# Two residual pre-norm graph layers: adjacency-masked attention, then adjacency mixing

A Trainium2 kernel in Tile, and a series of changes to it. Each change is traced through the code, then its result is given.

The kernel walks 32 pairs of batch elements, each pair a [128, 2, 2, 512] tile loaded on the sync queue into `xpool` and updated in place until `mix` stores it from the gpsimd queue. For each pair the vector and scalar engines normalise and rectify, the tensor engine transposes, projects, scores, attends, gathers and mixes, and both other engines empty the PSUM banks. Each pair's products with D-by-D matrices use a seven-product block scheme in `winograd`, which accumulates in three banks of `ps_m`. The loop is staggered: trip i loads pair i+3, normalises pair i+2, transposes and projects pair i+1, attends for pair i and mixes pair i-1. Every `work` tag has a single slot, so a new tile waits until all readers of the earlier one are done; semaphores generated from the tile accesses order the engines and the DMAs.

## The reference

~~~python
import numpy as np
import jax
import jax.numpy as jnp
def _softmax(x, axis=-1):
    return jax.nn.softmax(x, axis=axis)
def _gelu(x):
    return jax.nn.gelu(x, approximate=True)
def _silu(x):
    return jax.nn.silu(x)
def _sigmoid(x):
    return jax.nn.sigmoid(x)
def _layernorm(x, axis=-1, eps=1e-5):
    m = jnp.mean(x, axis=axis, keepdims=True)
    v = jnp.var(x, axis=axis, keepdims=True)
    return (x - m) / jnp.sqrt(v + eps)
def _scatter_add(tgt, idx, src, axis=0):
    return tgt.at[idx].add(src)
def _segment_sum(src, seg, n):
    return jax.ops.segment_sum(src, seg, n)
kernel_name = 'mk_adj_preln_d2_adj_512_d2737d'
def setup_inputs(seed: int = 0):
    np.random.seed(seed)
    _w = jnp.asarray
    def _rec_inputs():
        import jax
        import jax.numpy as jnp
        _gk = jax.random.key(seed)
        x = 7.22e-05 + 1 * jax.random.normal(jax.random.fold_in(_gk, 1), (64, 256, 512), jnp.float32)
        _a = jax.random.bernoulli(jax.random.fold_in(_gk, 2), 0.03125, (256, 256))
        _af = _a.astype(jnp.float32)
        adj = _af
        return x, adj
    x, adj = _rec_inputs()
    def _L0_gnn_setup():
        import jax, jax.numpy as jnp
        import numpy as np
        B, N, D = (8, 2048, 512)
        key = jax.random.key(seed)
        k1, k2, k3, k4, k5 = jax.random.split(key, 5)
        neuron_states = jax.random.normal(k1, (B, N, D), dtype=jnp.float32)
        adjacency = jax.random.randint(k2, (N, N), 0, 2).astype(jnp.float32)
        scale = 1.0 / np.sqrt(D)
        Wq = jax.random.normal(k3, (D, D), dtype=jnp.float32) * scale
        Wk = jax.random.normal(k4, (D, D), dtype=jnp.float32) * scale
        Wv = jax.random.normal(k5, (D, D), dtype=jnp.float32) * scale
        return {'neuron_states': neuron_states, 'adjacency': adjacency, 'Wq': Wq, 'Wk': Wk, 'Wv': Wv}
    _L0_gnn_all = _L0_gnn_setup()
    _L0_gnn_in = {k: v for k, v in _L0_gnn_all.items() if k in ('Wq', 'Wk', 'Wv', )}
    del _L0_gnn_all
    def _L1_gnn_setup():
        import jax, jax.numpy as jnp
        import numpy as np
        B, N, D, O = (8, 4096, 512, 512)
        key = jax.random.key(seed)
        k1, k2, k3, k4 = jax.random.split(key, 4)
        x = jax.random.normal(k1, (B, N, D), dtype=jnp.float32)
        adj = jax.random.uniform(k2, (N, N), dtype=jnp.float32)
        weight = jax.random.normal(k3, (D, O), dtype=jnp.float32) * 0.02
        bias = jax.random.normal(k4, (O,), dtype=jnp.float32) * 0.02
        return {'x': x, 'adj': adj, 'weight': weight, 'bias': bias}
    _L1_gnn_all = _L1_gnn_setup()
    _L1_gnn_in = {k: v for k, v in _L1_gnn_all.items() if k in ('weight', 'bias', )}
    del _L1_gnn_all
    return {
        "x": x,
        "adj": adj,
        "L0_gnn_Wq": _L0_gnn_in["Wq"],
        "L0_gnn_Wk": _L0_gnn_in["Wk"],
        "L0_gnn_Wv": _L0_gnn_in["Wv"],
        "L1_gnn_weight": _L1_gnn_in["weight"],
        "L1_gnn_bias": _L1_gnn_in["bias"],
    }
def reference(x, adj, L0_gnn_Wq, L0_gnn_Wk, L0_gnn_Wv, L1_gnn_weight, L1_gnn_bias):
    import jax
    import jax.numpy as jnp
    def _L0_gnn_ref(neuron_states, adjacency, Wq, Wk, Wv):
        import jax, jax.numpy as jnp
        import numpy as np
        B, N, D = (8, 2048, 512)
        q = jnp.einsum('bnd,ed->bne', neuron_states, Wq)
        k = jnp.einsum('bnd,ed->bne', neuron_states, Wk)
        v = jnp.einsum('bnd,ed->bne', neuron_states, Wv)
        rel = jnp.einsum('bnd,bmd->bnm', q, k)
        rel = adjacency.T[None, :, :] * rel
        rel = rel / jnp.linalg.norm(rel, axis=2, keepdims=True)
        return jnp.einsum('bnm,bmd->bnd', rel, v)
    def _L1_gnn_ref(x, adj, weight, bias):
        import jax, jax.numpy as jnp
        import numpy as np
        B, N, D, O = (8, 4096, 512, 512)
        y = jnp.einsum('nm,bmd->bnd', adj, x)
        out = jnp.einsum('bnd,do->bno', y, weight) + bias
        return out
    h = jnp.maximum(_layernorm(x, axis=-1), 0.0)
    x = x + _L0_gnn_ref(h, adj, L0_gnn_Wq, L0_gnn_Wk, L0_gnn_Wv)
    h = jnp.maximum(_layernorm(x, axis=-1), 0.0)
    x = x + _L1_gnn_ref(h, adj, L1_gnn_weight, L1_gnn_bias)
    return x
~~~

## The kernel

This version passes the check below.

~~~python
from contextlib import ExitStack
import concourse.bass as bass
import concourse.tile as tile
from concourse import mybir
from concourse.bass import ts
from concourse.masks import make_identity
from concourse._compat import with_exitstack
F32 = mybir.dt.float32
AF = mybir.ActivationFunctionType
ALU = mybir.AluOpType
EPS = 1e-5
@with_exitstack
def kernel_body(
    ctx: ExitStack,
    tc: tile.TileContext,
    x: bass.AP,
    adj: bass.AP,
    wq: bass.AP,
    wk: bass.AP,
    wv: bass.AP,
    weight: bass.AP,
    bias: bass.AP,
    out: bass.AP,
):
    nc = tc.nc
    P = 128
    B, N, D = x.shape
    DC = D // P
    NC = N // P
    NB = 2
    TC = NB * NC
    T = NB * N
    NP = B // NB
    HD = D // 2
    HT_ = T // 2
    HC = DC // 2
    xs = x.rearrange("(i b) (c p) d -> i p b c d", b=NB, p=P)
    outs = out.rearrange("(i b) (c p) d -> i p b c d", b=NB, p=P)
    const = ctx.enter_context(tc.tile_pool(name="const", bufs=1))
    xpool = ctx.enter_context(tc.tile_pool(name="xpool", bufs=5))
    work = ctx.enter_context(tc.tile_pool(name="work", bufs=1))
    small = ctx.enter_context(tc.tile_pool(name="small", bufs=3))
    ps_t = ctx.enter_context(tc.tile_pool(name="ps_t", bufs=1, space=bass.MemoryType.PSUM))
    ps_m = ctx.enter_context(tc.tile_pool(name="ps_m", bufs=6, space=bass.MemoryType.PSUM))
    ps_n = ctx.enter_context(tc.tile_pool(name="ps_n", bufs=1, space=bass.MemoryType.PSUM))
    X, H, HT, HS, G, V, R, H2, Y, YS = ({} for _ in range(10))
    def load(i):
        X[i] = xpool.tile([P, NB, NC, D], F32, tag="x", name=f"x_{i}")
        nc.sync.dma_start(out=X[i], in_=xs[i])
    load(0)
    ident = const.tile([P, P], F32, name="ident")
    make_identity(nc, ident)
    ones = const.tile([P, 1], F32, name="ones")
    nc.gpsimd.memset(ones, 1.0)
    wq_sb = work.tile([P, DC, D], F32, tag="g", name="wq_sb")
    wk_sb = work.tile([P, DC, D], F32, tag="v", name="wk_sb")
    wv_sb = work.tile([P, DC, D], F32, tag="yt", name="wv_sb")
    nc.scalar.dma_start(out=wq_sb, in_=wq.rearrange("(c p) d -> p c d", p=P))
    nc.scalar.dma_start(out=wk_sb, in_=wk.rearrange("(c p) d -> p c d", p=P))
    nc.scalar.dma_start(out=wv_sb, in_=wv.rearrange("(c p) d -> p c d", p=P))
    adj_sb = const.tile([P, NC, N], F32, name="adj_sb")
    nc.gpsimd.dma_start(out=adj_sb, in_=adj.rearrange("(c p) n -> p c n", p=P))
    w_sb = const.tile([P, DC, D], F32, name="w_sb")
    nc.gpsimd.dma_start(out=w_sb, in_=weight.rearrange("(c p) d -> p c d", p=P))
    bias_bc = const.tile([P, D], F32, name="bias_bc")
    nc.gpsimd.dma_start(
        out=bias_bc, in_=bass.AP(tensor=bias.tensor, offset=bias.offset, ap=[[0, P], [1, D]])
    )
    def flat(t):
        return t.rearrange("p b c d -> p (b c) d")
    def right_operands(w, name):
        def blk(j, k):
            return w[:, j * HC : (j + 1) * HC, k * HD : (k + 1) * HD]
        t = [const.tile([P, HC, HD], F32, name=f"{name}_t{n}") for n in range(1, 5)]
        nc.vector.tensor_sub(t[0], blk(0, 1), blk(0, 0))
        nc.vector.tensor_sub(t[1], blk(1, 1), t[0])
        nc.vector.tensor_sub(t[2], blk(1, 1), blk(0, 1))
        nc.vector.tensor_sub(t[3], blk(1, 0), t[1])
        return {1: blk(0, 0), 2: blk(1, 0), 3: blk(1, 1), 4: t[3], 5: t[0], 6: t[1], 7: t[2]}
    def left_blocks(at):
        return lambda i, j: at[:, j * HC : (j + 1) * HC, i]
    def left_sums(at, tag, i):
        s = work.tile([P, 4, HC, HT_], F32, tag=tag, name=f"{tag}_{i}")
        a = left_blocks(at)
        nc.vector.tensor_add(s[:, 0], a(1, 0), a(1, 1))
        nc.vector.tensor_sub(s[:, 1], s[:, 0], a(0, 0))
        nc.vector.tensor_sub(s[:, 2], a(0, 0), a(1, 0))
        nc.vector.tensor_sub(s[:, 3], a(0, 1), s[:, 1])
        return s
    def left_operands(at, s):
        a = left_blocks(at)
        return {1: a(0, 0), 2: a(0, 1), 3: s[:, 3], 4: a(1, 1), 5: s[:, 0], 6: s[:, 1], 7: s[:, 2]}
    def winograd(product, take):
        bank_a = ps_m.tile([P, 512], F32, tag="pm", name="bank_a")
        bank_c = ps_m.tile([P, 512], F32, tag="pm", name="bank_c")
        bank_b = ps_m.tile([P, 512], F32, tag="pm", name="bank_b")
        product(bank_a, 1, True)
        take(0, 0, bank_a, True)
        product(bank_c, 5, True)
        take(1, 1, bank_c, True)
        product(bank_a, 6, False)
        take(0, 1, bank_a, True)
        product(bank_c, 3, False)
        take(0, 1, bank_c, False)
        product(bank_a, 7, False)
        take(1, 1, bank_a, False)
        product(bank_b, 2, True)
        take(0, 0, bank_b, False)
        product(bank_a, 4, False)
        take(1, 0, bank_a, True)
    def product_tokens_moving(left, right):
        def product(bank, n, start):
            for e in range(HC):
                for d in range(HC):
                    nc.tensor.matmul(
                        bank[:, e * HT_ : (e + 1) * HT_], right[n][:, d, ts(e, P)], left[n][:, d, :],
                        start=(start and e == 0 and d == 0), stop=(d == HC - 1),
                        skip_group_check=True,
                    )
        return product
    def product_weights_moving(left, right):
        def product(bank, n, start):
            for b in range(NB):
                for d in range(HC):
                    nc.tensor.matmul(
                        bank[:, b * HD : (b + 1) * HD], left[n][:, d, ts(b, P)], right[n][:, d, :],
                        start=(start and b == 0 and d == 0), stop=(d == HC - 1),
                        skip_group_check=True,
                    )
        return product
    def norm_relu(dst, src):
        st = small.tile([P, TC, 6], F32, tag="st", name="st")
        mv = small.tile([P, TC, 2], F32, tag="mv", name="mv")
        rs = small.tile([P, TC], F32, tag="rs", name="rs")
        nb = small.tile([P, TC], F32, tag="nb", name="nb")
        for c in range(TC):
            nc.vector.bn_stats(st[:, c, :], src[:, c, :])
            nc.vector.bn_aggr(mv[:, c, :], st[:, c, :])
        nc.vector.tensor_scalar(rs, mv[:, :, 1], 0.0, EPS, op0=ALU.max, op1=ALU.add)
        nc.scalar.activation(rs, rs, AF.Sqrt)
        nc.vector.reciprocal(rs, rs)
        nc.vector.scalar_tensor_tensor(nb, mv[:, :, 0], -1.0, rs, op0=ALU.mult, op1=ALU.mult)
        for c in range(TC):
            nc.scalar.activation(
                dst[:, c, :], src[:, c, :], AF.Relu, bias=nb[:, c : c + 1], scale=rs[:, c : c + 1]
            )
    def ln0(i):
        H[i] = work.tile([P, TC, D], F32, tag="h", name=f"h_{i}")
        norm_relu(H[i], flat(X[i]))
    def transposes(i):
        h = H.pop(i)
        HT[i] = work.tile([P, DC, NC, NB * P], F32, tag="ht", name=f"ht_{i}")
        for d in range(DC):
            pt = ps_t.tile([P, T], F32, tag="pt", name="pt")
            for half in range(NC):
                for b in range(NB):
                    nc.tensor.transpose(
                        pt[:, ts(half * NB + b, P)], h[:, b * NC + half, ts(d, P)], ident
                    )
            nc.scalar.copy(HT[i][:, d].rearrange("p h t -> p (h t)"), pt)
        HS[i] = left_sums(HT[i], "hs", i)
    def project_g(i):
        G[i] = work.tile([P, DC, NC, HT_], F32, tag="g", name=f"g_{i}")
        def take(t, k, bank, first):
            dst = G[i][:, k * HC : (k + 1) * HC, t, :]
            src = bank.rearrange("p (e t) -> p e t", e=HC)
            if first:
                nc.scalar.copy(dst, src)
            else:
                nc.vector.tensor_add(dst, src, dst)
        winograd(product_tokens_moving(left_operands(HT[i], HS[i]), m_right), take)
    def project_v(i):
        V[i] = work.tile([P, NB, NC, D], F32, tag="v", name=f"v_{i}")
        def take(t, k, bank, first):
            dst = V[i][:, :, t, k * HD : (k + 1) * HD]
            src = bank.rearrange("p (b e) -> p b e", b=NB)
            if first:
                nc.scalar.copy(dst, src)
            else:
                nc.vector.tensor_add(dst, src, dst)
        winograd(product_weights_moving(left_operands(HT[i], HS.pop(i)), wv_right), take)
    def scores(i):
        ht, g = HT.pop(i), G.pop(i).rearrange("p e h (b n) -> p e h b n", b=NB)
        rel = work.tile([P, NB, NC, N], F32, tag="rel", name=f"rel_{i}")
        sq = work.tile([P, NB, NC, N], F32, tag="sq", name=f"sq_{i}")
        for b in range(NB):
            pm = ps_m.tile([P, NC, N], F32, tag="pm", name="prel")
            for m in range(NC):
                for e in range(DC):
                    nc.tensor.matmul(
                        pm[:, m, :], ht[:, e, m, ts(b, P)], g[:, e, :, b, :],
                        start=(e == 0), stop=(e == DC - 1),
                    )
            nc.vector.tensor_mul(rel[:, b], pm, adj_sb)
            nc.scalar.activation(sq[:, b], rel[:, b], AF.Square)
        R[i] = (rel, sq)
    def attend(i):
        (rel, sq), v, xt = R.pop(i), flat(V.pop(i)), flat(X[i])
        pu = []
        for b in range(NB):
            for n in range(NC):
                pm = ps_m.tile([P, 512], F32, tag="pm", name="pu")
                for m in range(NC):
                    nc.tensor.matmul(
                        pm[:, :D], rel[:, b, m, ts(n, P)], v[:, b * NC + m, :],
                        start=(m == 0), stop=(m == NC - 1),
                    )
                pu.append(pm)
        pn = ps_n.tile([P, TC], F32, tag="pn", name="pn")
        for b in range(NB):
            for n in range(NC):
                c = b * NC + n
                for m in range(NC):
                    nc.tensor.matmul(
                        pn[:, c : c + 1], sq[:, b, m, ts(n, P)], ones,
                        start=(m == 0), stop=(m == NC - 1),
                    )
        rn = small.tile([P, TC], F32, tag="rn", name="rn")
        nc.scalar.activation(rn, pn, AF.Sqrt)
        nc.vector.reciprocal(rn, rn)
        for c in range(TC):
            nc.vector.scalar_tensor_tensor(
                xt[:, c, :], pu[c][:, :D], rn[:, c : c + 1], xt[:, c, :],
                op0=ALU.mult, op1=ALU.add,
            )
    def ln1(i):
        H2[i] = work.tile([P, TC, D], F32, tag="h2", name=f"h2_{i}")
        xt = flat(X[i])
        norm_relu(H2[i], xt)
        for c in range(TC):
            nc.gpsimd.tensor_tensor(xt[:, c, :], xt[:, c, :], bias_bc, ALU.add)
    def gather(i):
        h2 = H2.pop(i)
        Y[i] = work.tile([P, DC, NC, NB, P], F32, tag="yt", name=f"yt_{i}")
        for b in range(NB):
            for d0 in range(0, DC, 2):
                pm = ps_m.tile([P, 2, N], F32, tag="pm", name="py")
                for d in range(2):
                    for m in range(NC):
                        nc.tensor.matmul(
                            pm[:, d, :], h2[:, b * NC + m, ts(d0 + d, P)], adjt_sb[:, m, :],
                            start=(m == 0), stop=(m == NC - 1),
                        )
                nc.scalar.copy(
                    Y[i][:, d0 : d0 + 2, :, b, :], pm.rearrange("p d (h n) -> p d h n", h=NC)
                )
        Y[i] = Y[i].rearrange("p d h b n -> p d h (b n)")
    def gather_sums(i):
        YS[i] = left_sums(Y[i], "ys", i)
    def mix(i):
        xt = X.pop(i)
        def take(t, k, bank, first):
            dst = xt[:, :, t, k * HD : (k + 1) * HD]
            nc.vector.tensor_add(dst, bank.rearrange("p (b e) -> p b e", b=NB), dst)
        winograd(product_weights_moving(left_operands(Y.pop(i), YS.pop(i)), w_right), take)
        nc.gpsimd.dma_start(out=outs[i], in_=xt)
    m_sb = const.tile([P, DC, D], F32, name="m_sb")
    for d in range(DC):
        pm = ps_m.tile([P, 512], F32, tag="pm", name="pw")
        for e in range(DC):
            nc.tensor.matmul(
                pm[:, :D], wq_sb[:, e, ts(d, P)], wk_sb[:, e, :],
                start=(e == 0), stop=(e == DC - 1),
            )
        nc.scalar.copy(m_sb[:, d, :], pm[:, :D])
    m_right = right_operands(m_sb, "m")
    wvt_sb = const.tile([P, DC, D], F32, name="wvt_sb")
    for d in range(DC):
        pt = ps_m.tile([P, 512], F32, tag="pm", name="ptw")
        for e in range(DC):
            nc.tensor.transpose(pt[:, ts(e, P)], wv_sb[:, e, ts(d, P)], ident)
        nc.scalar.copy(wvt_sb[:, d, :], pt[:, :D])
    wv_right = right_operands(wvt_sb, "wv")
    adjt_sb = const.tile([P, NC, N], F32, name="adjt_sb")
    pt = ps_m.tile([P, 512], F32, tag="pm", name="pta")
    for m in range(NC):
        for n in range(NC):
            nc.tensor.transpose(pt[:, m * N + n * P : m * N + (n + 1) * P], adj_sb[:, n, ts(m, P)], ident)
    nc.scalar.copy(adjt_sb, pt[:, : NC * N].rearrange("p (m n) -> p m n", m=NC))
    w_right = right_operands(w_sb, "w")
    ln0(0)
    for j in (1, 2):
        if j < NP:
            load(j)
    transposes(0)
    project_g(0)
    project_v(0)
    if NP > 1:
        ln0(1)
    for i in range(NP):
        nxt = i + 1 < NP
        if i + 3 < NP:
            load(i + 3)
        scores(i)
        if i > 0:
            gather_sums(i - 1)
        if nxt:
            transposes(i + 1)
        if i > 0:
            mix(i - 1)
        attend(i)
        if nxt:
            project_g(i + 1)
        ln1(i)
        if nxt:
            project_v(i + 1)
        if i + 2 < NP:
            ln0(i + 2)
        gather(i)
    gather_sums(NP - 1)
    mix(NP - 1)
_INS = ["x", "adj", "L0_gnn_Wq", "L0_gnn_Wk", "L0_gnn_Wv", "L1_gnn_weight", "L1_gnn_bias"]
_OUTS = [((64, 256, 512), "float32")]
def kernel(**inputs):
    import numpy as _np
    import concourse.bacc as _bacc
    import concourse.tile as _tile
    from concourse import mybir as _mybir
    from concourse.bass_utils import run_bass_kernel_spmd as _run
    nc = _bacc.Bacc("TRN2", target_bir_lowering=False, num_devices=1)
    arrays, args = {}, []
    for name in _INS:
        a = _np.ascontiguousarray(inputs[name])
        arrays[f"in_{name}_dram"] = a
        args.append(nc.dram_tensor(f"in_{name}_dram", a.shape, _mybir.dt.from_np(a.dtype), kind="ExternalInput").ap())
    for i, (shape, dtype) in enumerate(_OUTS):
        dt = _mybir.dt.from_np(_np.dtype(dtype))
        args.append(nc.dram_tensor(f"out_{i}_dram", shape, dt, kind="ExternalOutput").ap())
    with _tile.TileContext(nc) as tc:
        kernel_body(tc, *args)
    r = _run(nc, [arrays], core_ids=[0])
    got = tuple(r.results[0][f"out_{i}_dram"] for i in range(len(_OUTS)))
    return got[0]
~~~

## The check

Each version is built for the chip and then run in the instruction-level simulator with its race detector on. The run must end, and the outputs must be finite and agree with the reference within bounds. A version can fail by a data race (a PSUM bank conflict among them), a semaphore race, a deadlock, NaN or inf, wrong values, a read of memory that it has not written, or a refusal by the build. The simulator fills memory that was never written with NaN and refuses most reads of bytes that still belong to an earlier tile. Tile gives a tile its slot at its first write; tiles of one tag take their slots in the order in which the code first writes them, while other ready work may be reordered; a deadlock over slots is found when the kernel is built.

## Change 1, to the kernel above

~~~diff
--- before.py
+++ after.py
@@ -6,6 +6,8 @@
 from concourse.masks import make_identity
 from concourse._compat import with_exitstack
 F32 = mybir.dt.float32
+F32R = mybir.dt.float32r
+I32 = mybir.dt.int32
 AF = mybir.ActivationFunctionType
 ALU = mybir.AluOpType
 EPS = 1e-5
@@ -45,7 +47,8 @@
     ps_n = ctx.enter_context(tc.tile_pool(name="ps_n", bufs=1, space=bass.MemoryType.PSUM))
     X, H, HT, HS, G, V, R, H2, Y, YS = ({} for _ in range(10))
     def load(i):
-        X[i] = xpool.tile([P, NB, NC, D], F32, tag="x", name=f"x_{i}")
+        pool, tag = (const, "x_first") if i == 0 else (xpool, "x")
+        X[i] = pool.tile([P, NB, NC, D], F32, tag=tag, name=f"x_{i}")
         nc.sync.dma_start(out=X[i], in_=xs[i])
     load(0)
     ident = const.tile([P, P], F32, name="ident")
@@ -128,7 +131,7 @@
                         skip_group_check=True,
                     )
         return product
-    def norm_relu(dst, src):
+    def norm_relu(dst, src, split=None):
         st = small.tile([P, TC, 6], F32, tag="st", name="st")
         mv = small.tile([P, TC, 2], F32, tag="mv", name="mv")
         rs = small.tile([P, TC], F32, tag="rs", name="rs")
@@ -144,8 +147,12 @@
             nc.scalar.activation(
                 dst[:, c, :], src[:, c, :], AF.Relu, bias=nb[:, c : c + 1], scale=rs[:, c : c + 1]
             )
+            if split is not None:
+                nc.scalar.copy(split[:, 0, c, :], dst[:, c, :])
+                nc.vector.tensor_sub(split[:, 1, c, :], dst[:, c, :], split[:, 0, c, :].bitcast(F32))
     def ln0(i):
-        H[i] = work.tile([P, TC, D], F32, tag="h", name=f"h_{i}")
+        pool, tag = (const, "h_first") if i == 0 else (work, "h")
+        H[i] = pool.tile([P, TC, D], F32, tag=tag, name=f"h_{i}")
         norm_relu(H[i], flat(X[i]))
     def transposes(i):
         h = H.pop(i)
@@ -223,23 +230,32 @@
                 xt[:, c, :], pu[c][:, :D], rn[:, c : c + 1], xt[:, c, :],
                 op0=ALU.mult, op1=ALU.add,
             )
-    def ln1(i):
-        H2[i] = work.tile([P, TC, D], F32, tag="h2", name=f"h2_{i}")
+    def ln1(i, exact):
+        h2 = work.tile([P, TC, D], F32, tag="h2", name=f"h2_{i}")
         xt = flat(X[i])
-        norm_relu(H2[i], xt)
+        if exact:
+            H2[i] = work.tile([P, 2, TC, D], F32R, tag="h2s", name=f"h2s_{i}")
+            norm_relu(h2, xt, split=H2[i])
+        else:
+            H2[i] = h2
+            norm_relu(h2, xt)
         for c in range(TC):
             nc.gpsimd.tensor_tensor(xt[:, c, :], xt[:, c, :], bias_bc, ALU.add)
-    def gather(i):
+    def gather(i, exact):
         h2 = H2.pop(i)
+        if exact:
+            terms = [(h2[:, s], adjt_r[:, m, :], m) for m in range(NC) for s in range(2)]
+        else:
+            terms = [(h2, adjt_sb[:, m, :], m) for m in range(NC)]
         Y[i] = work.tile([P, DC, NC, NB, P], F32, tag="yt", name=f"yt_{i}")
         for b in range(NB):
             for d0 in range(0, DC, 2):
                 pm = ps_m.tile([P, 2, N], F32, tag="pm", name="py")
                 for d in range(2):
-                    for m in range(NC):
+                    for n, (left, right, m) in enumerate(terms):
                         nc.tensor.matmul(
-                            pm[:, d, :], h2[:, b * NC + m, ts(d0 + d, P)], adjt_sb[:, m, :],
-                            start=(m == 0), stop=(m == NC - 1),
+                            pm[:, d, :], left[:, b * NC + m, ts(d0 + d, P)], right,
+                            start=(n == 0), stop=(n == len(terms) - 1),
                         )
                 nc.scalar.copy(
                     Y[i][:, d0 : d0 + 2, :, b, :], pm.rearrange("p d (h n) -> p d h n", h=NC)
@@ -278,37 +294,57 @@
             nc.tensor.transpose(pt[:, m * N + n * P : m * N + (n + 1) * P], adj_sb[:, n, ts(m, P)], ident)
     nc.scalar.copy(adjt_sb, pt[:, : NC * N].rearrange("p (m n) -> p m n", m=NC))
     w_right = right_operands(w_sb, "w")
+    adjt_r = const.tile([P, NC, N], F32R, name="adjt_r")
+    nc.vector.tensor_copy(adjt_r, adjt_sb)
+    low = const.tile([P, NC * N], I32, name="low")
+    nc.vector.tensor_single_scalar(
+        low, adj_sb.rearrange("p c n -> p (c n)").bitcast(I32), 0xFFF, op=ALU.bitwise_and
+    )
+    low_max = const.tile([P, 1], F32, name="low_max")
+    nc.vector.tensor_reduce(low_max, low, axis=mybir.AxisListType.X, op=ALU.max)
+    pf = ps_m.tile([P, 512], F32, tag="pm", name="pf")
+    nc.tensor.matmul(pf[0:1, 0:1], low_max, ones, start=True, stop=True)
+    low_any = const.tile([1, 1], I32, name="low_any")
+    nc.vector.tensor_copy(low_any, pf[0:1, 0:1])
     ln0(0)
-    for j in (1, 2):
-        if j < NP:
-            load(j)
-    transposes(0)
-    project_g(0)
-    project_v(0)
-    if NP > 1:
-        ln0(1)
-    for i in range(NP):
-        nxt = i + 1 < NP
-        if i + 3 < NP:
-            load(i + 3)
-        scores(i)
-        if i > 0:
-            gather_sums(i - 1)
-        if nxt:
-            transposes(i + 1)
-        if i > 0:
-            mix(i - 1)
-        attend(i)
-        if nxt:
-            project_g(i + 1)
-        ln1(i)
-        if nxt:
-            project_v(i + 1)
-        if i + 2 < NP:
-            ln0(i + 2)
-        gather(i)
-    gather_sums(NP - 1)
-    mix(NP - 1)
+    def pairs(exact):
+        for j in (1, 2):
+            if j < NP:
+                load(j)
+        transposes(0)
+        project_g(0)
+        project_v(0)
+        if NP > 1:
+            ln0(1)
+        for i in range(NP):
+            nxt = i + 1 < NP
+            if i + 3 < NP:
+                load(i + 3)
+            scores(i)
+            if i > 0:
+                gather_sums(i - 1)
+            if nxt:
+                transposes(i + 1)
+            if i > 0:
+                mix(i - 1)
+            attend(i)
+            if nxt:
+                project_g(i + 1)
+            ln1(i, exact)
+            if nxt:
+                project_v(i + 1)
+            if i + 2 < NP:
+                ln0(i + 2)
+            gather(i, exact)
+        gather_sums(NP - 1)
+        mix(NP - 1)
+    first = X[0], H[0]
+    inexact = nc.values_load(low_any[0:1, 0:1], min_val=0, max_val=P * 0xFFF)
+    with tc.If(inexact > 0) as either:
+        pairs(False)
+    X[0], H[0] = first
+    with either.Else():
+        pairs(True)
 _INS = ["x", "adj", "L0_gnn_Wq", "L0_gnn_Wk", "L0_gnn_Wv", "L1_gnn_weight", "L1_gnn_bias"]
 _OUTS = [((64, 256, 512), "float32")]
 def kernel(**inputs):
~~~

The change adds a runtime `tc.If`/`Else` on adjacency's low mantissa bits, with a float32r gather in the `Else` branch, and gives `x_first` and `h_first` their own tiles. Two things are to be checked: whether every slot that `pairs(False)` needs is free while `first` stays held for `pairs(True)`, and whether `low_any` is zero only when `adjt_r` and the two halves of `h2s` preserve the product.

`load(0)` and `ln0(0)` write tags `x_first` and `h_first` in `const`, used by nothing else, so `ln0(1)` finds the one `h` slot of `work` empty. Later single-slot tiles follow the readers of their predecessors: `transposes(i + 1)` and `project_g(i + 1)` follow `scores(i)`, and `project_v(i + 1)` follows `attend(i)`. `ln0(i + 2)` follows `transposes(i + 1)`, and `scores(i + 1)`, `ln1(i + 1)` and `gather(i + 1)` follow `attend(i)`, `gather(i)` and `mix(i)`. At `load(i + 3)` the `x` tag holds at most pairs i-1 to i+3, five tiles for five slots. These tiles end inside their branch; of the pair tiles only `first` spans both, and one branch executes.

`low` keeps 12 bits per adjacency pattern. `low_max` is at most 4,095, and the matmul with `ones` sums 128 non-negative values, at most 524,160, exact in fp32. So `low_any` is zero exactly when all those bits are clear. The check's adjacency is 0.0 and 1.0 (0x3F800000), one significant bit, which `adjt_r` keeps. `split[:, 0]` holds rounded h and `split[:, 1]` what the rounding dropped. `terms` holds 2 × 2 = 4 matmuls with `start` on the first, so both halves enter the sum.

Verdict: it passes the check.

Result: the version passed the check.

## Change 2, on top of change 1

~~~diff
--- before.py
+++ after.py
@@ -39,7 +39,7 @@
     xs = x.rearrange("(i b) (c p) d -> i p b c d", b=NB, p=P)
     outs = out.rearrange("(i b) (c p) d -> i p b c d", b=NB, p=P)
     const = ctx.enter_context(tc.tile_pool(name="const", bufs=1))
-    xpool = ctx.enter_context(tc.tile_pool(name="xpool", bufs=5))
+    xpool = ctx.enter_context(tc.tile_pool(name="xpool", bufs=4))
     work = ctx.enter_context(tc.tile_pool(name="work", bufs=1))
     small = ctx.enter_context(tc.tile_pool(name="small", bufs=3))
     ps_t = ctx.enter_context(tc.tile_pool(name="ps_t", bufs=1, space=bass.MemoryType.PSUM))
~~~

The change lowers `xpool` from five buffers to four, while the first pair's input remains in `x_first`. Two things are to be checked: whether in each branch the slot that `load(i + 3)` waits for is released by work that does not depend on that load, and whether a reused slot is written only after the `outs` store in `mix` has read it.

In either branch `load(1)` and `load(2)` take two `x` slots, `load(3)` at i = 0 the third and `load(4)` at i = 1 the fourth; pair 0 sits in `x_first`. At i = 2 `load(5)` finds pairs 1 to 4 resident and waits for `X[1]`, last used in `mix(1)` of the same trip. In general `load(i + 3)` waits for `mix(i - 1)` in trip i, while the first reader of pair i+3 is `ln0(i + 3)` in trip i+1. Nothing up to `mix(i - 1)` reads that pair, and `nc.sync` inside the branch issues only loads, so the slot is released.

The last accessor of a pair is `nc.gpsimd.dma_start(out=outs[i], in_=xt)`, and a release depends on every accessor. The Trainium skill's page "DMA: Bandwidth & Descriptors" says that queues do not order two DMAs and that the full completion count does. The reusing load waits for that count, so the store has read the slot. Every store of `pairs(False)` lies inside it, so `pairs(True)` starts with four free slots.

Verdict: it passes the check.

Result: the version passed the check.

## Change 3, on top of change 1

~~~diff
--- before.py
+++ after.py
@@ -47,8 +47,7 @@
     ps_n = ctx.enter_context(tc.tile_pool(name="ps_n", bufs=1, space=bass.MemoryType.PSUM))
     X, H, HT, HS, G, V, R, H2, Y, YS = ({} for _ in range(10))
     def load(i):
-        pool, tag = (const, "x_first") if i == 0 else (xpool, "x")
-        X[i] = pool.tile([P, NB, NC, D], F32, tag=tag, name=f"x_{i}")
+        X[i] = xpool.tile([P, NB, NC, D], F32, tag="x", name=f"x_{i}")
         nc.sync.dma_start(out=X[i], in_=xs[i])
     load(0)
     ident = const.tile([P, P], F32, name="ident")
@@ -151,8 +150,7 @@
                 nc.scalar.copy(split[:, 0, c, :], dst[:, c, :])
                 nc.vector.tensor_sub(split[:, 1, c, :], dst[:, c, :], split[:, 0, c, :].bitcast(F32))
     def ln0(i):
-        pool, tag = (const, "h_first") if i == 0 else (work, "h")
-        H[i] = pool.tile([P, TC, D], F32, tag=tag, name=f"h_{i}")
+        H[i] = work.tile([P, TC, D], F32, tag="h", name=f"h_{i}")
         norm_relu(H[i], flat(X[i]))
     def transposes(i):
         h = H.pop(i)
@@ -307,15 +305,15 @@
     low_any = const.tile([1, 1], I32, name="low_any")
     nc.vector.tensor_copy(low_any, pf[0:1, 0:1])
     ln0(0)
+    for j in (1, 2):
+        if j < NP:
+            load(j)
+    transposes(0)
+    project_g(0)
+    project_v(0)
+    if NP > 1:
+        ln0(1)
     def pairs(exact):
-        for j in (1, 2):
-            if j < NP:
-                load(j)
-        transposes(0)
-        project_g(0)
-        project_v(0)
-        if NP > 1:
-            ln0(1)
         for i in range(NP):
             nxt = i + 1 < NP
             if i + 3 < NP:
@@ -338,11 +336,12 @@
             gather(i, exact)
         gather_sums(NP - 1)
         mix(NP - 1)
-    first = X[0], H[0]
+    begun = [dict(t) for t in (X, H, HT, HS, G, V)]
     inexact = nc.values_load(low_any[0:1, 0:1], min_val=0, max_val=P * 0xFFF)
     with tc.If(inexact > 0) as either:
         pairs(False)
-    X[0], H[0] = first
+    for t, kept in zip((X, H, HT, HS, G, V), begun):
+        t.update(kept)
     with either.Else():
         pairs(True)
 _INS = ["x", "adj", "L0_gnn_Wq", "L0_gnn_Wk", "L0_gnn_Wv", "L1_gnn_weight", "L1_gnn_bias"]
~~~

The change moves the opening loads, transposes, projections and `ln0(1)` ahead of the `If`, returns the first tiles to shared tags, and restores six dictionaries before `Else`. Two things are to be checked: whether `pairs(False)` can obtain the single slots of `h`, `ht`, `hs`, `g` and `v` while `pairs(True)` still reads their tiles, and whether five `xpool` slots suffice with `X[0]` to `X[2]` held for `Else`.

When `begun` is taken, `HT[0]`, `G[0]`, `V[0]` and `H[1]` are in their dictionaries; `H[0]` and `HS[0]` were popped, so `hs` is free. Both branches call `scores(0)`, which reads `HT[0]`, and a release depends on all readers, so `HT[0]` keeps the one `ht` slot until `Else`. In trip 0 of `pairs(False)`, `transposes(1)` fills the single `pt` bank for d = 0, but the `nc.scalar.copy` into `HT[1]` has no `ht` slot. That bank is never emptied, so the `pt` for d = 1 waits. `H[1]` keeps `h`, so `ln0(2)` waits as well. `Else` cannot start before the `If` block ends, the block cannot end without `HT[1]`, and `HT[1]` needs `scores(0)` of `Else`. The circle is closed.

`X[0]` to `X[2]` hold three of the five `x` slots for `Else`, and `load(3)` and `load(4)` take the rest. `load(5)` waits for `X[3]`, released by `mix(3)`, which reads nothing of pair 5. Two slots could alternate, but `mix(3)` lies behind the blocked `transposes(1)`, so this load stays blocked too.

Verdict: it deadlocks.

Result: the version deadlocked.

~~~text
DeadlockException: Deadlock detected!
Tile x_5_867 (needed by I-868, InstDMACopy from kernel.py::51) is waiting for a slot of tag 'x' of pool 'xpool' (bufs=5); all of that tag's slots are held by x_0_76, x_1_209, x_2_211, x_3_357, x_4_590.
Tile pt_390 (needed by I-391, InstMatmult from kernel.py::162) is waiting for a slot of tag 'pt' (without tag= or offset=, a tile's tag is its name) of pool 'ps_t' (bufs=1); all of that tag's slots are held by pt_384.
Tile ht_1_383 (needed by I-389, InstTensorCopy from kernel.py::165) is waiting for a slot of tag 'ht' of pool 'work' (bufs=1); all of that tag's slots are held by ht_0_213.
Tile h_2_544 (needed by I-561, InstActivation from kernel.py::146) is waiting for a slot of tag 'h' of pool 'work' (bufs=1); all of that tag's slots are held by h_1_321.
[cut]
~~~

## Change 4, on top of change 2

~~~diff
--- before.py
+++ after.py
@@ -47,8 +47,7 @@
     ps_n = ctx.enter_context(tc.tile_pool(name="ps_n", bufs=1, space=bass.MemoryType.PSUM))
     X, H, HT, HS, G, V, R, H2, Y, YS = ({} for _ in range(10))
     def load(i):
-        pool, tag = (const, "x_first") if i == 0 else (xpool, "x")
-        X[i] = pool.tile([P, NB, NC, D], F32, tag=tag, name=f"x_{i}")
+        X[i] = xpool.tile([P, NB, NC, D], F32, tag="x", name=f"x_{i}")
         nc.sync.dma_start(out=X[i], in_=xs[i])
     load(0)
     ident = const.tile([P, P], F32, name="ident")
@@ -151,8 +150,7 @@
                 nc.scalar.copy(split[:, 0, c, :], dst[:, c, :])
                 nc.vector.tensor_sub(split[:, 1, c, :], dst[:, c, :], split[:, 0, c, :].bitcast(F32))
     def ln0(i):
-        pool, tag = (const, "h_first") if i == 0 else (work, "h")
-        H[i] = pool.tile([P, TC, D], F32, tag=tag, name=f"h_{i}")
+        H[i] = work.tile([P, TC, D], F32, tag="h", name=f"h_{i}")
         norm_relu(H[i], flat(X[i]))
     def transposes(i):
         h = H.pop(i)
@@ -307,15 +305,15 @@
     low_any = const.tile([1, 1], I32, name="low_any")
     nc.vector.tensor_copy(low_any, pf[0:1, 0:1])
     ln0(0)
+    for j in (1, 2):
+        if j < NP:
+            load(j)
+    transposes(0)
+    project_g(0)
+    project_v(0)
+    if NP > 1:
+        ln0(1)
     def pairs(exact):
-        for j in (1, 2):
-            if j < NP:
-                load(j)
-        transposes(0)
-        project_g(0)
-        project_v(0)
-        if NP > 1:
-            ln0(1)
         for i in range(NP):
             nxt = i + 1 < NP
             if i + 3 < NP:
@@ -338,11 +336,12 @@
             gather(i, exact)
         gather_sums(NP - 1)
         mix(NP - 1)
-    first = X[0], H[0]
+    begun = [dict(t) for t in (X, H, HT, HS, G, V)]
     inexact = nc.values_load(low_any[0:1, 0:1], min_val=0, max_val=P * 0xFFF)
     with tc.If(inexact > 0) as either:
         pairs(False)
-    X[0], H[0] = first
+    for t, kept in zip((X, H, HT, HS, G, V), begun):
+        t.update(kept)
     with either.Else():
         pairs(True)
 _INS = ["x", "adj", "L0_gnn_Wq", "L0_gnn_Wk", "L0_gnn_Wv", "L1_gnn_weight", "L1_gnn_bias"]
~~~

With `xpool` at four buffers, the change moves the opening loads, transposes, projections and `ln0(1)` before the `If`, and returns the first tiles to shared tags. Two things are to be checked: whether `pairs(False)` can obtain the single slots of `h`, `ht`, `hs`, `g` and `v` while `begun` tiles await `Else`, and whether its loads can proceed with `X[0]` to `X[2]` held in `xpool`.

`transposes(0)`, `project_g(0)`, `project_v(0)` and `ln0(1)` now precede the `If`, so `begun` keeps `HT[0]`, `G[0]`, `V[0]` and `H[1]`, each in the single slot of its tag. `hs` is free, since `project_v(0)` popped `HS[0]`. `HT[0]` is read by `scores(0)` in both branches and is released only after the second. In trip 0 of `pairs(False)`, `transposes(1)` fills the one `pt` bank, but its copy needs the `ht` slot. The bank stays full, so the next `pt` waits, and `H[1]` keeps `h` from `ln0(2)`. The `If` block waits for `ht`, `ht` waits for `scores(0)` of `Else`, and `Else` waits for the block to end.

Three of four `x` slots hold `X[0]` to `X[2]` for `Else`, and `load(3)` takes the fourth. `load(4)` needs `mix(3)` to release `X[3]`. That is a second circle: the `pm` tiles of `gather(3)` are first written after those of `project_g(4)`, which needs pair 4. In the code the `ht` circle comes first, in trip 0; `load(4)` belongs to trip 1.

Verdict: it deadlocks.

Result: the version deadlocked.

~~~text
DeadlockException: Deadlock detected!
Tile x_4_590 (needed by I-591, InstDMACopy from kernel.py::51) is waiting for a slot of tag 'x' of pool 'xpool' (bufs=4); all of that tag's slots are held by x_0_76, x_1_209, x_2_211, x_3_357.
Tile pt_390 (needed by I-391, InstMatmult from kernel.py::162) is waiting for a slot of tag 'pt' (without tag= or offset=, a tile's tag is its name) of pool 'ps_t' (bufs=1); all of that tag's slots are held by pt_384.
Tile ht_1_383 (needed by I-389, InstTensorCopy from kernel.py::165) is waiting for a slot of tag 'ht' of pool 'work' (bufs=1); all of that tag's slots are held by ht_0_213.
Tile h_2_544 (needed by I-561, InstActivation from kernel.py::146) is waiting for a slot of tag 'h' of pool 'work' (bufs=1); all of that tag's slots are held by h_1_321.
[cut]
~~~

## Change 5, on top of change 1

~~~diff
--- before.py
+++ after.py
@@ -47,8 +47,7 @@
     ps_n = ctx.enter_context(tc.tile_pool(name="ps_n", bufs=1, space=bass.MemoryType.PSUM))
     X, H, HT, HS, G, V, R, H2, Y, YS = ({} for _ in range(10))
     def load(i):
-        pool, tag = (const, "x_first") if i == 0 else (xpool, "x")
-        X[i] = pool.tile([P, NB, NC, D], F32, tag=tag, name=f"x_{i}")
+        X[i] = xpool.tile([P, NB, NC, D], F32, tag="x", name=f"x_{i}")
         nc.sync.dma_start(out=X[i], in_=xs[i])
     load(0)
     ident = const.tile([P, P], F32, name="ident")
@@ -151,8 +150,7 @@
                 nc.scalar.copy(split[:, 0, c, :], dst[:, c, :])
                 nc.vector.tensor_sub(split[:, 1, c, :], dst[:, c, :], split[:, 0, c, :].bitcast(F32))
     def ln0(i):
-        pool, tag = (const, "h_first") if i == 0 else (work, "h")
-        H[i] = pool.tile([P, TC, D], F32, tag=tag, name=f"h_{i}")
+        H[i] = work.tile([P, TC, D], F32, tag="h", name=f"h_{i}")
         norm_relu(H[i], flat(X[i]))
     def transposes(i):
         h = H.pop(i)
@@ -338,11 +336,12 @@
             gather(i, exact)
         gather_sums(NP - 1)
         mix(NP - 1)
-    first = X[0], H[0]
+    begun = [dict(t) for t in (X, H, HT, HS, G, V)]
     inexact = nc.values_load(low_any[0:1, 0:1], min_val=0, max_val=P * 0xFFF)
     with tc.If(inexact > 0) as either:
         pairs(False)
-    X[0], H[0] = first
+    for t, kept in zip((X, H, HT, HS, G, V), begun):
+        t.update(kept)
     with either.Else():
         pairs(True)
 _INS = ["x", "adj", "L0_gnn_Wq", "L0_gnn_Wk", "L0_gnn_Wv", "L1_gnn_weight", "L1_gnn_bias"]
~~~

The change allocates the first pair's X and H tiles from the shared `x` and `h` tags and restores six dictionaries, instead of `first`, before `Else`. Two things are to be checked: whether `ln0(1)` inside `pairs(False)` can obtain the one `h` slot while `transposes(0)` in `Else` still reads `H[0]`, and whether the remaining `xpool` slots carry every load while `X[0]` is held.

`ln0(0)` runs before the `If` and writes `H[0]` into tag `h` of `work`, which has one slot. `begun` keeps `H[0]`, and `t.update(kept)` puts it back, so `transposes(0)` reads the same tile in `pairs(False)` and again in `pairs(True)`. Its release depends on both readers. Inside `pairs(False)`, `ln0(1)` writes `H[1]` under the same tag and finds 1 of 1 slots held. The slot is released only after `transposes(0)` of `Else`; the `Else` block is scheduled only after the whole `If` block; the `If` block contains `ln0(1)`. That closes the circle.

`X[0]` is likewise held for `Else`, in one of five `x` slots. `load(1)` to `load(4)` fill the other four, and `load(5)` waits for `X[1]`, released by the store in `mix(1)`. `mix(1)` reads nothing of pair 5, so four slots alone would let the loads continue. Yet `mix(1)` needs `transposes(1)`, which needs the blocked `H[1]`, so `load(5)` stays blocked behind the `h` circle.

Verdict: it deadlocks.

Result: the version deadlocked.

~~~text
DeadlockException: Deadlock detected!
Tile h_1_336 (needed by I-353, InstActivation from kernel.py::146) is waiting for a slot of tag 'h' of pool 'work' (bufs=1); all of that tag's slots are held by h_0_188.
Tile x_5_867 (needed by I-868, InstDMACopy from kernel.py::51) is waiting for a slot of tag 'x' of pool 'xpool' (bufs=5); all of that tag's slots are held by x_0_76, x_1_224, x_2_226, x_3_357, x_4_590.
If the tiles on a line above must be live at the same time, raise bufs= for their tag or give some of them another tag.
  line 364, in kernel: with _tile.TileContext(nc) as tc:
~~~
